# A change to a kernel

A Trainium2 kernel in raw Bass. Each change is traced through the code before it is run; then its result is given, and at the end why.

## The inputs

From the reference program:

~~~python
kernel_name = 'mk_adaln_ffn_d1_seqx_r4_10e621'
~~~

The reference program's inputs, by name, type and shape:

~~~text
x: float32 [8, 256, 1024]
itok_B_1_14: int32 [8]
L0_cond_weight: float32 [16, 1024, 1024]
L0_ffn_gamma: float32 [1024]
L0_ffn_beta: float32 [1024]
L0_ffn_w1: float32 [1024, 1024]
L0_ffn_b1: float32 [1024]
L0_ffn_w3: float32 [1024, 1024]
L0_ffn_b3: float32 [1024]
~~~

## The kernel

This version passes the check below. Parts that the changes do not touch are left out, as marked.

~~~python
from contextlib import ExitStack
import concourse.bass as bass
from concourse import mybir
F32 = mybir.dt.float32
F32R = mybir.dt.float32r
BF16 = mybir.dt.bfloat16
I16 = mybir.dt.int16
I32 = mybir.dt.int32
ALU = mybir.AluOpType
ACT = mybir.ActivationFunctionType
AX_X = mybir.AxisListType.X
P = 128
BLK = 32
BANK = 512
EPS = 1e-5
QMAX = 127.0
SMIN = 1e-8
MAGIC = 12582912.0
def adaln_ffn_kernel(nc, x, ids, weight, gamma, beta, w1, b1, w3, b3, out):
    B, S, D = x.shape
    N_ADAPTERS = weight.shape[0]
    TT = S // P
    KH = D // BANK
    CH = 2
    UNITS = KH * CH
    CB = D // P
    CU = CB // CH
    NQ = P // BLK
    JX = D // NQ
    JQ = JX // CH
    KB = BANK // BLK
    RT = D // P
    PREP = 2 * RT
    PARTS = (range(0, 4), range(4, 8), range(8, 12), range(12, 14), range(14, 16))
    VECTOR_TILE = 12
    WORK_BANKS = 4
    HALVES = 2
    RB = BANK // P
    assert (TT, KH, UNITS) == (2, 2, 4) and CB * S == CU * BANK
    with ExitStack() as ctx:
        def sb(name, shape, dtype):
            return ctx.enter_context(nc.sbuf_tensor(name, shape, dtype))
        def psum(name, shape):
            return ctx.enter_context(nc.psum_tensor(name, shape, F32))
        def sem(name):
            return ctx.enter_context(nc.semaphore(name))
        w_nat = sb("w_nat", [P, 2, KB, JQ], F32)
        w_t = sb("w_t", [P, 2, CU, BANK], F32)
        w_hi = sb("w_hi", [P, UNITS, CU, BANK], F32R)
        w_lo = sb("w_lo", [P, UNITS, CU, BANK], F32R)
        x_hi = sb("x_hi", [P, CB, S], F32R)
        x_lo = sb("x_lo", [P, CB, S], F32R)
# ... lines 53 to 84 left out
        rows_1 = [y[0:1, 0], y[0:1, 1], w_scale_row[0:1, 0], w_scale_row[0:1, 1]]
        y_ps = psum("y_ps", [P, KH, TT, BANK])
        work_ps = psum("work_ps", [P, WORK_BANKS, BANK])
        work_pair = work_ps[:, 2:4, :]
        def transposed(n, dtype):
            return work_ps[:, n, :].bitcast(dtype).rearrange("p (c k) -> p c k", k=P)
        ids_loaded = sem("ids_loaded")
        rows_loaded = sem("rows_loaded")
        x_loaded = sem("x_loaded")
        x_res_loaded = sem("x_res_loaded")
        first_loaded = [sem(f"first_loaded{k}") for k in range(HALVES * (1 + UNITS))]
        first_transposed = sem("first_transposed")
        first_hi_ready = sem("first_hi_ready")
        first_lo_ready = sem("first_lo_ready")
        w_loaded = [sem(f"w_loaded{s}") for s in range(2)]
        prep_loaded = [sem(f"prep_loaded{s}") for s in range(PREP)]
        stored = [sem(f"stored{t}") for t in range(TT)]
        consts_zeroed = sem("consts_zeroed")
        consts_ready = sem("consts_ready")
        act_warmed = sem("act_warmed")
        w_transposed = sem("w_transposed")
        w_hi_ready = sem("w_hi_ready")
        w_lo_ready = sem("w_lo_ready")
        w_used = sem("w_used")
        x_transposed = sem("x_transposed")
# ... lines 110 to 112 left out
        y_done = sem("y_done")
        y_copied = sem("y_copied")
        y_stats = sem("y_stats")
        mean_var_ready = sem("mean_var_ready")
# ... lines 117 to 145 left out
        wq_inv_ready = sem("wq_inv_ready")
        wq_rounded = [sem(f"wq_rounded{part}") for part in range(len(PARTS))]
        wq_transposed = sem("wq_transposed")
        wq_ready = sem("wq_ready")
        wq_ready_last = sem("wq_ready_last")
        rows_ready = sem("rows_ready")
# ... lines 152 to 156 left out
        last_scaled = sem("last_scaled")
        last_out_ready = sem("last_out_ready")
        diag_ready = sem("diag_ready")
        scale_row_done = sem("scale_row_done")
        scale_row_ready = sem("scale_row_ready")
        def is_first(b):
            return isinstance(b, int) and b == 0
        def wait_past(eng, semaphore, count):
            if not (isinstance(count, int) and count <= 0):
                eng.wait_ge(semaphore, count)
        def unit_count(b, u):
            return UNITS * (b - 1) + u + 1
        x_first = o
        w_first = [w_nat[:, n].rearrange("p kb j -> p (kb j)").rearrange("p (rb j) -> p rb j", j=BANK)
                   for n in range(2)]
        def first_step(k):
            item, half = divmod(k, HALVES)
            blocks = slice(2 * half, 2 * half + 2)
            banks = (work_ps[:, blocks], y_ps[:, half], work_ps[:, blocks], y_ps[:, 1], y_ps[:, 0])[item]
            if item > 0:
                return banks, w_hi[:, item - 1, blocks], w_lo[:, item - 1, blocks]
            columns = slice(CU * half, CU * (half + 1))
            return banks.rearrange("p b k -> p (b k)").rearrange("p (c s) -> p c s", s=S), x_hi[:, columns], x_lo[:, columns]
        x_nat = w_nat[:, 0].rearrange("p kb j -> p (kb j)").rearrange("p (sb j) -> p sb j", j=JX)
        x_nat_1 = a[:].rearrange("p t (k j) -> p (t k) j", j=JX)
        x_t, x_t_1 = (w_t[:, n].rearrange("p c k -> p (c k)").rearrange("p (c s) -> p c s", s=S)
                      for n in range(2))
        def is_second(b):
            return isinstance(b, int) and b == 1
        def wait_unit_used(eng, b, u):
            if u % CH == CH - 1:
                wait_past(eng, y_done, UNITS * b + u + 1)
            else:
                wait_past(eng, w_used, KH * b + u // CH + 1)
        block = ctx.enter_context(nc.Block())
        @block.sync
        def _(sp):
            def load_x(b):
                dst = x_nat_1 if is_second(b) else x_nat
                if is_second(b):
                    sp.wait_ge(wq_transposed, TT)
                else:
                    sp.wait_ge(w_transposed, unit_count(b, 0))
                for q in range(NQ):
                    src = x[bass.ds(b, 1), :, q * JX:(q + 1) * JX]
                    sp.dma_start(dst[BLK * q:BLK * (q + 1)], src.rearrange("o (sb s) j -> s (o sb) j", s=BLK)
                                 ).then_inc(x_loaded, 16)
            def load_residual(b):
                if is_first(b):
                    sp.wait_ge(wq_transposed, PREP)
                wait_past(sp, out_ready, TT * b)
                src = x[bass.ds(b, 1)].rearrange("o (t p) d -> p (o t) d", p=P)
                sp.dma_start(x_res[:], src).then_inc(x_res_loaded, 16)
            def load_units(b, units):
                adapter = sp.value_load(ids_sb[0:1, bass.ds(b, 1)], min_val=0, max_val=N_ADAPTERS - 1)
                for u in units:
                    kh, ch = divmod(u, CH)
                    if is_second(b) and u < 2:
                        sp.wait_ge(first_transposed, HALVES * (1 + u + 2 + 1))
                    elif is_second(b) or u != 2:
                        sp.wait_ge(w_transposed, unit_count(b, u) - 2)
                    else:
                        sp.wait_ge(x_transposed, b)
                    for q in range(NQ):
# ... lines 221 to 225 left out
            def load_first_x():
                for half in range(HALVES):
                    cols = slice(half * BANK, (half + 1) * BANK)
                    sp.dma_start(x_first[:, :, cols], x[0, :, cols].rearrange("(t p) j -> p t j", p=P)
                                 ).then_inc(first_loaded[half], 16)
            def load_first_units(units):
                adapter = sp.value_load(ids_sb[0:1, 0:1], min_val=0, max_val=N_ADAPTERS - 1)
                for u in units:
                    kh, ch = divmod(u, CH)
                    if u >= 2:
                        sp.wait_ge(first_transposed, HALVES * (1 + u - 2 + 1))
                    for half in range(HALVES):
                        width = BANK // HALVES
                        j0 = ch * BANK + half * width
                        src = weight[bass.ds(adapter, 1), kh * BANK:(kh + 1) * BANK, j0:j0 + width]
                        sp.dma_start(w_first[u % 2][:, :, half * width:(half + 1) * width],
                                     src.rearrange("o (rb p) j -> p (o rb) j", p=P)
                                     ).then_inc(first_loaded[HALVES * (1 + u) + half], 16)
            def load_prep(tiles):
                for i in tiles:
                    if i == 8:
                        sp.wait_ge(first_transposed, HALVES)
                        sp.wait_ge(rows_ready, 4)
                    wait_past(sp, wq_transposed, (i - 9 if i < 14 else i - 5) if i >= 12 else 0)
                    src = (w1, w3)[i // RT][(i % RT) * P:(i % RT + 1) * P, :]
                    sp.dma_start(prep_slot[i], src).then_inc(prep_loaded[i], 16)
            def store(b):
                for t in range(TT):
                    sp.wait_ge(out_ready, TT * b + t + 1)
                    dst = out[bass.ds(b, 1), t * P:(t + 1) * P, :].rearrange("o p d -> (o p) d")
                    sp.dma_start(dst, o[:, t, :]).then_inc(stored[t], 16)
            def store_last():
                for t in range(TT):
                    for half in range(KH):
                        cols = slice(half * BANK, (half + 1) * BANK)
                        sp.wait_ge(last_out_ready, KH * t + half + 1)
                        sp.dma_start(out[B - 1, t * P:(t + 1) * P, cols], o[:, t, cols]).then_inc(stored[t], 16)
            def iteration(b):
                inside = not isinstance(b, int)
                if inside or b + 1 < B:
                    load_units(b + 1, (0, 1))
                if inside or 2 <= b:
                    store(b - 2)
                load_residual(b - 1)
                if inside or b + 1 < B:
                    load_x(b + 1)
                    load_units(b + 1, (3, 2))
# ... lines 273 to 275 left out
            load_first_units((0, 1))
            for k, src in enumerate((gamma, beta, b1, b3)):
                sp.dma_start(rows_1[k], src.rearrange("(o n) -> o n", o=1)).then_inc(rows_loaded, 16)
            load_prep(range(0, 4))
# ... lines 280 to 298 left out
        def _(pool):
            def normalisers(b):
                mean, variance = (mean_var[:, :, k:k + 1].rearrange("p t o -> p (t o)") for k in (0, 1))
                pool.wait_ge(mean_var_ready, TT * (b + 1))
                pool.tensor_tensor(var_eps[:], variance, eps[:], ALU.add).then_inc(var_eps_ready, 1)
                pool.tensor_tensor(minus_mean[:], mean, minus_one[:], ALU.mult).then_inc(minus_mean_ready, 1)
                pool.wait_ge(var_eps_ready, b + 1)
                wait_past(pool, normed, TT * b)
                pool.tensor_tensor(rstd[:], var_eps[:], minus_half[:], ALU.pow).then_inc(rstd_ready, 1)
                pool.wait_ge(minus_mean_ready, b + 1)
                pool.wait_ge(rstd_ready, b + 1)
                pool.tensor_tensor(shift[:], minus_mean[:], rstd[:], ALU.mult).then_inc(shift_ready, 1)
            def scale_and_shift(f):
                for t in range(TT):
                    n = TT * f + t + 1
                    pool.wait_ge(normed, n)
                    pool.tensor_tensor(y[:, t, :], y[:, t, :], gamma_row, ALU.mult).then_inc(gamma_done, 1)
                    pool.wait_ge(gamma_done, n)
                    pool.tensor_tensor(y[:, t, :], y[:, t, :], beta_row, ALU.add).then_inc(h_ready, 1)
            def finish(f):
                for t in range(TT):
                    n = TT * f + t + 1
                    pool.wait_ge(ffn2_scaled, n)
                    pool.tensor_tensor(o[:, t, :], o[:, t, :], w_scale_row[:, 1, :], ALU.mult
                                       ).then_inc(out_scaled, 1)
                    pool.wait_ge(out_scaled, n)
                    pool.wait_ge(x_b3_ready, n)
                    pool.tensor_tensor(o[:, t, :], o[:, t, :], x_res[:, t, :], ALU.add).then_inc(out_ready, 1)
            def residual(f):
                pool.wait_ge(x_res_loaded, 16 * (f + 1))
                for t in range(TT):
                    pool.tensor_tensor(x_res[:, t, :], x_res[:, t, :], b3_row, ALU.add).then_inc(x_b3_ready, 1)
            def add_b1(f):
                for t in range(TT):
                    pool.wait_ge(ffn1_scaled, KH * (TT * f + t + 1))
                    pool.tensor_tensor(a[:, t, :], a[:, t, :], b1_row, ALU.add).then_inc(ffn1_biased, 1)
            def low_w(b, u):
                n = unit_count(b, u)
                pool.wait_ge(w_hi_ready, n)
                pool.tensor_tensor(w_lo[:, u], w_t[:, u % 2], w_hi[:, u].bitcast(F32), ALU.subtract
                                   ).then_inc(w_lo_ready, 1)
            def round_prep(part):
                pool.wait_ge(wq_inv_ready, part + 1)
                for i in PARTS[part]:
                    pool.tensor_scalar(prep_slot[i], prep_slot[i], wq_inv[:, i:i + 1], magic[:],
                                       ALU.mult, ALU.add).then_inc(wq_rounded[part], 1)
            def diagonal(n):
                pool.wait_ge(wq_scale_ready, (2, len(PARTS))[n])
                if n == 1:
                    pool.wait_ge(x_transposed, 1)
                pool.tensor_tensor(diag[n].rearrange("p (i k) -> p i k", k=P),
                                   ident[:].unsqueeze(1).broadcast_to([P, RT, P]),
                                   wq_scale[:, RT * n:RT * (n + 1)].unsqueeze(2).broadcast_to([P, RT, P]),
                                   ALU.mult).then_inc(diag_ready, 1)
            def iteration(b):
                scale_and_shift(b - 1)
                if not isinstance(b, int) or 2 <= b:
                    finish(b - 2)
                add_b1(b - 1)
                residual(b - 1)
                normalisers(b)
            pool.memset(ident[:], 0.0).then_inc(consts_zeroed, 1)
            pool.memset(ident_16[:], 0.0).then_inc(consts_zeroed, 1)
            pool.memset(ones[:], 1.0).then_inc(consts_ready, 1)
            pool.memset(magic[:], MAGIC).then_inc(consts_ready, 1)
            pool.memset(minus_half[:], -0.5).then_inc(consts_ready, 1)
            pool.memset(minus_one[:], -1.0).then_inc(consts_ready, 1)
            pool.memset(eps[:], EPS).then_inc(consts_ready, 1)
            pool.wait_ge(consts_zeroed, 2)
            for eye in (ident, ident_16):
                pool.affine_select(out=eye[:], in_=eye[:], compare_op=ALU.not_equal, fill=1.0, base=0,
                                   pattern=[[-1, P]], channel_multiplier=1).then_inc(consts_ready, 1)
            pool.wait_ge(consts_ready, 7)
            pool.wait_ge(rows_loaded, 64)
            for k in range(4):
                pool.partition_broadcast(rows[:, k], rows_1[k]).then_inc(rows_ready, 1)
            diagonal(0)
            round_prep(2)
            low_w(1, 0)
            diagonal(1)
            normalisers(0)
            iteration(1)
            with pool.Fori(2, B - 1) as b:
                iteration(b)
            iteration(B - 1)
            finish(B - 2)
            residual(B - 1)
        @block.scalar
        def _(act):
            def split_w(b, u):
                act.wait_ge(w_transposed, unit_count(b, u))
                wait_unit_used(act, b - 1, u)
                act.activation(w_hi[:, u], w_t[:, u % 2], ACT.Copy).then_inc(w_hi_ready, 1)
            def split_first(k):
                banks, hi, lo = first_step(k)
                act.wait_ge(first_transposed, k + 1)
                act.activation(hi, banks, ACT.Copy).then_inc(first_hi_ready, 1)
            def split_x(b):
                act.wait_ge(x_transposed, b)
                act.wait_ge(y_done, UNITS * b)
                act.activation(x_hi[:], x_t, ACT.Copy).then_inc(x_hi_ready, 1)
            def split_x_1(ch):
                half = slice(CU * ch, CU * (ch + 1))
                act.wait_ge(x_transposed, 1)
                if ch == 0:
                    act.wait_ge(w_used, KH)
                else:
                    act.wait_ge(y_done, UNITS)
                act.activation(x_hi[:, half], x_t_1[:, half], ACT.Copy).then_inc(x_hi_ready, 1)
            def copy_y(b, kh):
                for t in range(TT):
                    act.wait_ge(y_done, UNITS * b + TT * kh + t + 1)
                    if kh == 0:
                        wait_past(act, h_transposed, TT * (b - 1) + t + 1)
                    act.activation(y[:, t, kh * BANK:(kh + 1) * BANK], y_ps[:, kh, t, :], ACT.Copy
                                   ).then_inc(y_copied, 1)
            def normalise(b):
                for t in range(TT):
                    act.wait_ge(shift_ready, b + 1)
                    act.wait_ge(y_copied, UNITS * b + TT * (KH - 1) + t + 1)
                    act.activation(y[:, t, :], y[:, t, :], ACT.Identity, scale=rstd[:, t:t + 1],
                                   bias=shift[:, t:t + 1]).then_inc(normed, 1)
            def round_h(f, t):
                act.wait_ge(h_inv_ready, TT * f + t + 1)
                act.activation(y[:, t, :], y[:, t, :], ACT.Identity, scale=h_inv[:, t:t + 1], bias=magic[:]
                               ).then_inc(h_rounded, 1)
            def round_g(f, t):
                act.wait_ge(g_inv_ready, TT * f + t + 1)
                act.activation(a[:, t, :], a[:, t, :], ACT.Identity, scale=g_inv[:, t:t + 1], bias=magic[:]
                               ).then_inc(g_rounded, 1)
            def take_h(f, t):
                act.wait_ge(h_transposed, TT * f + t + 1)
                wait_past(act, ffn2_done, KH * (TT * (f - 1) + t + 1))
                act.activation(q_t[:, t], transposed(t, I16), ACT.Copy
                               ).then_inc(h_t_ready, 1)
            def take_g(f, t):
                act.wait_ge(g_transposed, TT * f + t + 1)
                act.wait_ge(ffn1_done, KH * (TT * f + t + 1))
                act.activation(q_t[:, t], transposed(t, I16), ACT.Copy
                               ).then_inc(g_t_ready, 1)
            def gelu(f, t):
                act.wait_ge(ffn1_biased, TT * f + t + 1)
                act.activation(a[:, t, :], a[:, t, :], ACT.Gelu).then_inc(g_ready, 1)
            def scale_ffn2(f, t):
                act.wait_ge(ffn2_done, KH * (TT * f + t + 1))
                wait_past(act, stored[t], 16 * f)
                act.activation(o[:, t, :].rearrange("p (h k) -> p h k", k=BANK), y_ps[:, t], ACT.Identity,
                               scale=g_scale[:, t:t + 1]).then_inc(ffn2_scaled, 1)
            def round_prep(part):
                act.wait_ge(wq_inv_ready, part + 1)
                for i in PARTS[part]:
                    act.activation(prep_slot[i], prep_slot[i], ACT.Identity, scale=wq_inv[:, i:i + 1], bias=magic[:]
                                   ).then_inc(wq_rounded[part], 1)
            def take_prep(tiles):
                for i in tiles:
                    act.wait_ge(wq_transposed, i + 1)
                    act.activation(w_q[i // RT][:, :, (i % RT) * P:(i % RT + 1) * P], transposed(i % WORK_BANKS, I16), ACT.Copy).then_inc(wq_ready, 1)
            def take_scale_row(n):
                act.wait_ge(scale_row_done, n + 1)
                act.activation(w_scale_row[:, n, :].rearrange("p (h k) -> p h k", k=BANK), (y_ps[:, 1], work_pair)[n], ACT.Copy
                               ).then_inc(scale_row_ready, 1)
            def iteration(b):
                last = isinstance(b, int) and b == B - 1
                f = b - 1
                split_w(b, 2)
                if is_first(f):
                    for n in range(2):
                        take_scale_row(n)
                round_h(f, 0)
                take_h(f, 0)
                split_w(b, 3)
                round_h(f, 1)
                copy_y(b, 0)
                take_h(f, 1)
                if not last:
                    split_w(b + 1, 0)
                gelu(f, 0)
                if not last:
                    split_w(b + 1, 1)
                round_g(f, 0)
                gelu(f, 1)
                round_g(f, 1)
                take_g(f, 0)
                copy_y(b, 1)
                if not last:
                    split_x(b + 1)
                take_g(f, 1)
                scale_ffn2(f, 0)
                if not last:
                    normalise(b)
                scale_ffn2(f, 1)
            def last_ffn():
                def gelu_half(t, half):
                    part = a[:, t, half * BANK:(half + 1) * BANK]
                    act.wait_ge(last_biased, KH * t + half + 1)
                    act.activation(part, part, ACT.Gelu).then_inc(last_gelu_done, 1)
                f = B - 1
                for t in range(TT):
                    take_h(f, t)
                for half in range(KH):
                    gelu_half(0, half)
                round_g(f, 0)
                gelu_half(1, 0)
                take_g(f, 0)
                gelu_half(1, 1)
                take_g(f, 1)
            act.wait_ge(consts_ready, 7)
            act.activation(act_warm[:], magic[:], ACT.Gelu).then_inc(act_warmed, 1)
            for k in range(HALVES * 3):
                split_first(k)
            round_prep(0)
            for k in range(HALVES * 3, HALVES * 4):
                split_first(k)
            take_prep(PARTS[0])
            act.wait_ge(rows_ready, 4)
            copy_y(0, 0)
            split_first(HALVES * 4)
            round_prep(1)
            split_first(HALVES * 4 + 1)
            take_prep(PARTS[1])
            split_x_1(0)
            split_w(1, 0)
            take_prep(PARTS[2])
            copy_y(0, 1)
            split_x_1(1)
            split_w(1, 1)
            normalise(0)
            iteration(1)
            with act.Fori(2, B - 1) as b:
                iteration(b)
            iteration(B - 1)
            last_ffn()
        @block.vector
        def _(dve):
            def transpose_w(b, u):
                n = unit_count(b, u)
                dve.wait_ge(w_loaded[u % 2], 16 * NQ * (2 * (b - 1) + u // 2 + 1))
                wait_past(dve, w_lo_ready, n - 2)
                if u == (1 if is_second(b) else 2):
                    dve.wait_ge(x_lo_ready, b + 1)
                dve.transpose(w_t[:, u % 2].rearrange("p c (kb s) -> p kb c s", s=BLK),
                              w_nat[:, u % 2].rearrange("p kb (c r) -> p kb c r", r=BLK)
                              ).then_inc(w_transposed, 1)
            def low_w(b, u):
                dve.wait_ge(w_hi_ready, unit_count(b, u))
                dve.tensor_tensor(w_lo[:, u], w_t[:, u % 2], w_hi[:, u].bitcast(F32), ALU.subtract
                                  ).then_inc(w_lo_ready, 1)
            def low_first(k):
                banks, hi, lo = first_step(k)
                dve.wait_ge(first_hi_ready, k + 1)
                dve.tensor_tensor(lo, banks, hi.bitcast(F32), ALU.subtract).then_inc(first_lo_ready, 1)
            def transpose_x(b):
                dve.wait_ge(x_loaded, 16 * NQ * b)
                second = is_second(b)
                if not second:
                    dve.wait_ge(w_lo_ready, unit_count(b, 0))
                dst, src = (x_t_1, x_nat_1) if second else (x_t, x_nat)
                dve.transpose(dst.rearrange("p c (sb s) -> p sb c s", s=BLK),
                              src.rearrange("p sb (c r) -> p sb c r", r=BLK)).then_inc(x_transposed, 1)
            def low_x(b):
                dve.wait_ge(x_hi_ready, b + 1)
                dve.tensor_tensor(x_lo[:], x_t, x_hi[:].bitcast(F32), ALU.subtract).then_inc(x_lo_ready, 1)
            def low_x_1(ch):
                half = slice(CU * ch, CU * (ch + 1))
                dve.wait_ge(x_hi_ready, ch + 1)
                dve.tensor_tensor(x_lo[:, half], x_t_1[:, half], x_hi[:, half].bitcast(F32), ALU.subtract
                                  ).then_inc(x_lo_ready, 1)
            def statistics(b, kh):
                for t in range(TT):
                    dve.wait_ge(y_copied, UNITS * b + TT * kh + t + 1)
                    if kh == 0:
                        wait_past(dve, mean_var_ready, TT * (b - 1) + t + 1)
                    dve.bn_stats(stats[:, t, kh, :], y[:, t, kh * BANK:(kh + 1) * BANK]).then_inc(y_stats, 1)
            def mean_and_variance(b):
                dve.wait_ge(consts_ready, 7)
                dve.wait_ge(y_stats, UNITS * b + UNITS)
                wait_past(dve, shift_ready, b)
                for t in range(TT):
                    dve.bn_aggr(mean_var[:, t, :], stats[:, t].rearrange("p h s -> p (h s)")
                                ).then_inc(mean_var_ready, 1)
            def scales(maximum, scale, inverse, n, max_n, max_ready, scale_ready, inv_ready):
                dve.wait_ge(max_ready, max_n)
                dve.tensor_scalar(scale, maximum, 1.0 / QMAX, SMIN, ALU.mult, ALU.max).then_inc(scale_ready, 1)
                dve.wait_ge(scale_ready, n)
                dve.reciprocal(inverse, scale).then_inc(inv_ready, 1)
            def scales_h(f, t):
                dve.wait_ge(h_ready, TT * f + t + 1)
                dve.tensor_reduce(h_max[:, t:t + 1], y[:, t, :], AX_X, ALU.max, apply_absolute_value=True
                                  ).then_inc(h_max_ready, 1)
                n = TT * f + t + 1
                scales(h_max[:, t:t + 1], h_scale[:, t:t + 1], h_inv[:, t:t + 1], n, n,
                       h_max_ready, h_scale_ready, h_inv_ready)
            def scales_g(f, t):
                dve.wait_ge(g_ready, TT * f + t + 1)
                dve.tensor_reduce(g_max[:, t:t + 1], a[:, t, :], AX_X, ALU.max, apply_absolute_value=True
                                  ).then_inc(g_max_ready, 1)
                n = TT * f + t + 1
                scales(g_max[:, t:t + 1], g_scale[:, t:t + 1], g_inv[:, t:t + 1], n, n,
                       g_max_ready, g_scale_ready, g_inv_ready)
            def scales_prep(part):
                tiles = PARTS[part]
                for i in tiles:
                    dve.wait_ge(prep_loaded[i], 16)
                    dve.tensor_reduce(wq_max[:, i:i + 1], prep_slot[i], AX_X, ALU.max, apply_absolute_value=True
                                      ).then_inc(wq_max_ready, 1)
                columns = slice(tiles[0], tiles[-1] + 1)
                scales(wq_max[:, columns], wq_scale[:, columns], wq_inv[:, columns], part + 1, tiles[-1] + 1,
                       wq_max_ready, wq_scale_ready, wq_inv_ready)
            def round_prep(part):
                dve.wait_ge(wq_inv_ready, part + 1)
                for i in PARTS[part]:
                    dve.tensor_scalar(prep_slot[i], prep_slot[i], wq_inv[:, i:i + 1], magic[:],
                                      ALU.mult, ALU.add).then_inc(wq_rounded[part], 1)
            def take_prep(tiles):
                for i in tiles:
                    dve.wait_ge(wq_transposed, i + 1)
                    dve.tensor_copy(w_q[i // RT][:, :, (i % RT) * P:(i % RT + 1) * P],
                                    transposed(i % WORK_BANKS, I16)).then_inc(wq_ready_last, 1)
            def rescale1(f, t):
                ps = y_ps[:, 1] if t == 0 else work_pair
                if is_first(f):
                    dve.wait_ge(scale_row_ready, 2)
                for half in range(KH):
                    cols = slice(half * BANK, (half + 1) * BANK)
                    dve.wait_ge(ffn1_done, KH * (TT * f + t) + half + 1)
                    dve.scalar_tensor_tensor(a[:, t, cols], ps[:, half, :], h_scale[:, t:t + 1],
                                             w_scale_row[:, 0, cols], ALU.mult, ALU.mult
                                             ).then_inc(ffn1_scaled, 1)
            def iteration(b):
                last = isinstance(b, int) and b == B - 1
                f = b - 1
                transpose_w(b, 2)
                scales_h(f, 0)
                low_w(b, 2)
                transpose_w(b, 3)
                scales_h(f, 1)
                low_w(b, 3)
                statistics(b, 0)
                if not last:
                    transpose_w(b + 1, 0)
                rescale1(f, 0)
                if not last:
                    transpose_w(b + 1, 1)
                rescale1(f, 1)
                scales_g(f, 0)
                if not last:
                    low_w(b + 1, 0)
                scales_g(f, 1)
                if not last:
                    transpose_x(b + 1)
                    low_w(b + 1, 1)
                statistics(b, 1)
                mean_and_variance(b)
                if not last:
                    low_x(b + 1)
            def last_ffn():
                f = B - 1
                def cols(half):
                    return slice(half * BANK, (half + 1) * BANK)
                def rescale_and_bias(t):
                    for half in range(KH):
                        n = KH * t + half + 1
                        part = a[:, t, cols(half)]
                        ps = y_ps[:, 1] if t == 0 else work_pair
                        dve.wait_ge(ffn1_done, KH * TT * f + n)
                        dve.scalar_tensor_tensor(part, ps[:, half, :], h_scale[:, t:t + 1],
                                                 w_scale_row[:, 0, cols(half)], ALU.mult, ALU.mult
                                                 ).then_inc(ffn1_scaled, 1)
                        dve.wait_ge(ffn1_scaled, KH * TT * f + n)
                        dve.tensor_tensor(part, part, b1_row[:, cols(half)], ALU.add).then_inc(last_biased, 1)
                def scales_of_halves(t):
                    for half in range(KH):
                        dve.wait_ge(last_gelu_done, KH * t + half + 1)
                        dve.tensor_reduce(g_half_max[:, t, half:half + 1], a[:, t, cols(half)], AX_X, ALU.max,
                                          apply_absolute_value=True).then_inc(g_half_max_ready, 1)
                    dve.wait_ge(g_half_max_ready, KH * (t + 1))
                    dve.tensor_tensor(g_max[:, t:t + 1], g_half_max[:, t, 0:1], g_half_max[:, t, 1:2], ALU.max
                                      ).then_inc(g_max_ready, 1)
                    n = TT * f + t + 1
                    scales(g_max[:, t:t + 1], g_scale[:, t:t + 1], g_inv[:, t:t + 1], n, n,
                           g_max_ready, g_scale_ready, g_inv_ready)
                for t in range(TT):
                    dve.wait_ge(mean_var_ready, TT * f + t + 1)
                    dve.scalar_tensor_tensor(y[:, t, :], y[:, t, :], mean_var[:, t, 0:1], gamma_row,
                                             ALU.subtract, ALU.mult).then_inc(last_gamma_done, 1)
                    dve.wait_ge(last_gamma_done, t + 1)
                    dve.wait_ge(rstd_ready, B)
# ... lines 686 to 698 left out
                for t in range(TT):
                    dve.wait_ge(stored[t], 16 * f)
                    dve.wait_ge(x_b3_ready, TT * f + t + 1)
                    for half in range(KH):
                        part = o[:, t, cols(half)]
                        dve.wait_ge(ffn2_done, KH * (TT * f + t) + half + 1)
                        dve.scalar_tensor_tensor(part, y_ps[:, t, half, :], g_scale[:, t:t + 1],
                                                 w_scale_row[:, 1, cols(half)], ALU.mult, ALU.mult
                                                 ).then_inc(last_scaled, 1)
                        dve.wait_ge(last_scaled, KH * t + half + 1)
                        dve.tensor_tensor(part, part, x_res[:, t, cols(half)], ALU.add
                                          ).then_inc(last_out_ready, 1)
            for k in range(HALVES * 3):
                low_first(k)
            scales_prep(0)
            for k in range(HALVES * 3, HALVES * 4):
                low_first(k)
            scales_prep(1)
            for k in range(HALVES * 4, HALVES * 5):
                low_first(k)
            statistics(0, 0)
            scales_prep(2)
            transpose_x(1)
            transpose_w(1, 0)
            low_x_1(0)
            scales_prep(3)
            dve.wait_ge(consts_ready, 7)
            round_prep(3)
            statistics(0, 1)
            mean_and_variance(0)
            low_x_1(1)
            transpose_w(1, 1)
            scales_prep(4)
            round_prep(4)
            dve.wait_ge(w_lo_ready, 1)
            low_w(1, 1)
            take_prep(range(VECTOR_TILE, PREP))
            iteration(1)
            with dve.Fori(2, B - 1) as b:
                iteration(b)
            iteration(B - 1)
            last_ffn()
        @block.tensor
        def _(pe):
            def adapter_unit(b, u, t):
                kh, ch = divmod(u, CH)
                for c in range(CU):
                    tokens = slice(t * P, (t + 1) * P)
                    hi, lo = x_hi[:, CU * ch + c, tokens], x_lo[:, CU * ch + c, tokens]
                    begin, end = ch == 0 and c == 0, ch == CH - 1 and c == CU - 1
                    ps = y_ps[:, kh, t, :]
                    pe.matmul(ps, hi, w_hi[:, u, c], start=begin, stop=False)
                    pe.matmul(ps, hi, w_lo[:, u, c], start=False, stop=False)
                    last = pe.matmul(ps, lo, w_hi[:, u, c], start=False, stop=end)
                if ch == CH - 1:
                    last.then_inc(y_done, 1)
                elif t == TT - 1:
                    last.then_inc(w_used, 1)
            def transpose_tile(src, n, done):
                halves = src.bitcast(BF16).rearrange("p (k two) -> p k two", two=2)[:, :, 0]
                blocks = transposed(n, BF16)
                for c in range(CB):
                    last = pe.transpose(blocks[:, c, :], halves[:, c * P:(c + 1) * P], ident_16[:])
                last.then_inc(done, 1)
            def ffn_half(t, w, ps, half, done):
                for c in range(CB):
                    last = pe.matmul(ps[:, half, :], q_t[:, t, c, :], w[:, c, half * BANK:(half + 1) * BANK],
                                     start=c == 0, stop=c == CB - 1)
                last.then_inc(done, 1)
            def transpose_h(f, t):
                pe.wait_ge(h_rounded, TT * f + t + 1)
                transpose_tile(y[:, t, :], t, h_transposed)
            def transpose_g(f, t):
                pe.wait_ge(g_rounded, TT * f + t + 1)
                transpose_tile(a[:, t, :], t, g_transposed)
            def transpose_first(k):
                item, half = divmod(k, HALVES)
                pe.wait_ge(first_loaded[k], 16)
                banks = first_step(k)[0]
                if item == 2:
                    pe.wait_ge(first_lo_ready, half + 1)
                elif item == 3:
                    pe.wait_ge(first_lo_ready, k if half else HALVES * 2)
                elif item == 4:
                    if half:
                        pe.wait_ge(first_lo_ready, k)
                    else:
                        pe.wait_ge(y_copied, TT)
                for n in range(2):
                    c = 2 * half + n
                    for r in range(RB):
                        if item == 0:
                            dst, t = banks[:, 2 * n + r // TT, (r % TT) * P:(r % TT + 1) * P], r % TT
                            block = 2 * c + r // TT
                            src = x_first[:, t, block * P:(block + 1) * P]
                        else:
                            dst = banks[:, n, r * P:(r + 1) * P]
                            src = w_first[(item - 1) % 2][:, r, c * P:(c + 1) * P]
                        last = pe.transpose(dst, src, ident[:])
                last.then_inc(first_transposed, 1)
            def prepare(part):
                for n, i in enumerate(PARTS[part]):
                    pe.wait_ge(wq_rounded[part], n + 1)
                    if i < WORK_BANKS:
                        pe.wait_ge(first_lo_ready, HALVES * 3)
                    else:
                        pe.wait_ge(wq_ready, i + 1 - WORK_BANKS)
                    transpose_tile(prep_slot[i], i % WORK_BANKS, wq_transposed)
            def scale_row(n):
                pe.wait_ge(diag_ready, n + 1)
                for half in range(KH):
                    last = pe.matmul((y_ps[:, 1], work_pair)[n][:, half, :], ones[:], diag[n][:, half * BANK:(half + 1) * BANK],
                                     start=True, stop=True)
                last.then_inc(scale_row_done, 1)
            def adapter_waits(b, u):
                pe.wait_ge(w_lo_ready, unit_count(b, u))
                if is_second(b) and u < 2:
                    pe.wait_ge(x_lo_ready, u + 1)
                if u == 0:
                    if is_second(b):
                        pe.wait_ge(first_lo_ready, HALVES * (1 + UNITS))
                    else:
                        pe.wait_ge(x_lo_ready, b + 1)
                        wait_past(pe, ffn2_scaled, TT * (b - 2) + 1)
                elif u == 2:
                    wait_past(pe, ffn1_scaled, KH * (TT * (b - 1) + 1))
            def iteration(b):
                f = b - 1
                adapter_waits(b, 0)
                adapter_unit(b, 0, 0)
                adapter_unit(b, 0, 1)
                if is_second(b):
                    prepare(3)
                adapter_waits(b, 1)
                adapter_unit(b, 1, 0)
                if is_second(b):
                    prepare(4)
                    pe.wait_ge(y_copied, UNITS)
                    scale_row(0)
                    pe.wait_ge(wq_ready, VECTOR_TILE)
                    pe.wait_ge(wq_ready_last, PREP - VECTOR_TILE)
                    scale_row(1)
                transpose_h(f, 0)
                adapter_unit(b, 1, 1)
                if is_first(f):
                    pe.wait_ge(scale_row_ready, 2)
                pe.wait_ge(y_copied, UNITS * (f + 1))
                wait_past(pe, ffn2_scaled, TT * f)
                pe.wait_ge(h_t_ready, TT * f + 1)
                ffn_half(0, w_q[0], y_ps[:, 1], 0, ffn1_done)
                transpose_h(f, 1)
                ffn_half(0, w_q[0], y_ps[:, 1], 1, ffn1_done)
                pe.wait_ge(h_t_ready, TT * f + 2)
                for half in range(KH):
                    ffn_half(1, w_q[0], work_pair, half, ffn1_done)
                adapter_waits(b, 2)
                adapter_unit(b, 2, 0)
                adapter_unit(b, 2, 1)
                adapter_waits(b, 3)
                adapter_unit(b, 3, 0)
                transpose_g(f, 0)
                adapter_unit(b, 3, 1)
                transpose_g(f, 1)
                pe.wait_ge(y_copied, UNITS * b + TT)
                pe.wait_ge(g_t_ready, TT * f + 1)
                for half in range(KH):
                    ffn_half(0, w_q[1], y_ps[:, 0], half, ffn2_done)
                pe.wait_ge(g_t_ready, TT * f + 2)
                pe.wait_ge(y_copied, UNITS * (b + 1))
                for half in range(KH):
                    ffn_half(1, w_q[1], y_ps[:, 1], half, ffn2_done)
            def last_ffn():
                f = B - 1
# ... lines 872 to 874 left out
                for half in range(KH):
                    ffn_half(0, w_q[0], y_ps[:, 1], half, ffn1_done)
                transpose_h(f, 1)
                pe.wait_ge(h_t_ready, TT * f + 2)
                for half in range(KH):
                    ffn_half(1, w_q[0], work_pair, half, ffn1_done)
                transpose_g(f, 0)
                pe.wait_ge(g_t_ready, TT * f + 1)
                for half in range(KH):
                    ffn_half(0, w_q[1], y_ps[:, 0], half, ffn2_done)
                pe.wait_ge(last_rounded, 1)
                transpose_tile(a[:, 1, :], 1, g_transposed)
                pe.wait_ge(g_t_ready, TT * f + 2)
                for half in range(KH):
                    ffn_half(1, w_q[1], y_ps[:, 1], half, ffn2_done)
            def first_unit(u):
                pe.wait_ge(first_lo_ready, HALVES * (2 + u))
                for t in range(TT):
                    adapter_unit(0, u, t)
            pe.wait_ge(consts_ready, 7)
            for k in range(HALVES * 3):
                transpose_first(k)
            first_unit(0)
            transpose_first(HALVES * 3)
            first_unit(1)
            transpose_first(HALVES * 3 + 1)
            prepare(0)
            first_unit(2)
            transpose_first(HALVES * 4)
            prepare(1)
            transpose_first(HALVES * 4 + 1)
            first_unit(3)
            prepare(2)
            iteration(1)
            with pe.Fori(2, B - 1) as b:
                iteration(b)
            iteration(B - 1)
            last_ffn()
_INPUTS = ("x", "itok_B_1_14", "L0_cond_weight", "L0_ffn_gamma", "L0_ffn_beta",
           "L0_ffn_w1", "L0_ffn_b1", "L0_ffn_w3", "L0_ffn_b3")
def kernel(**inputs):
    import numpy as np
    import concourse.bacc as bacc
    from concourse.bass_utils import run_bass_kernel_spmd
    nc = bacc.Bacc("TRN2", target_bir_lowering=False, num_devices=1)
    arrays, args = {}, []
    for name in _INPUTS:
        array = np.ascontiguousarray(inputs[name])
        arrays[f"in_{name}"] = array
        args.append(nc.dram_tensor(f"in_{name}", array.shape, mybir.dt.from_np(array.dtype),
                                   kind="ExternalInput").ap())
    out = nc.dram_tensor("out", arrays["in_x"].shape, F32, kind="ExternalOutput").ap()
# ... lines 927 to 929 left out
~~~

## The check

Each version is built for the chip and then run in the instruction-level simulator with its race detector on. The run must end, and the outputs must be finite and agree with the reference within bounds. A version can fail by a data race, a semaphore race, a deadlock, NaN or inf, wrong values, a read of memory that it has not written, or a refusal by the build. The simulator fills memory that was never written with NaN and refuses most reads of bytes that still belong to an earlier tile. The race detector takes semaphore waits and drains, with what follows from them, as order. Queue order serves between TensorE's matmuls and transposes, except in the row-tile case below; on another engine it does not order a compute instruction's write after an earlier compute instruction's read, whatever the distance. It also counts as data races, when nothing orders them, two engines on one PSUM bank and 32-partition quadrant, reads included; two matmuls from different row tiles of one tiling mode into one bank and quadrant; and two Pool instructions in which different Q7 cores both read or both write the same 16 partitions, the cores being counted from each operand's start partition. A wait on an engine's compute instruction covers its earlier compute instructions. Most reads of SBUF or PSUM bytes last written under another tensor's name are refused, padding included.

## Change 1, to the kernel above

~~~diff
--- before.py
+++ after.py
@@ -172,7 +172,8 @@
         def first_step(k):
             item, half = divmod(k, HALVES)
             blocks = slice(2 * half, 2 * half + 2)
-            banks = (work_ps[:, blocks], y_ps[:, half], work_ps[:, blocks], y_ps[:, 1], y_ps[:, 0])[item]
+            banks = (work_ps[:, blocks], y_ps[:, half], work_ps[:, blocks],
+                     (y_ps[:, 1], work_ps[:, 2:4])[half], (y_ps[:, 0], work_ps[:, 0:2])[half])[item]
             if item > 0:
                 return banks, w_hi[:, item - 1, blocks], w_lo[:, item - 1, blocks]
             columns = slice(CU * half, CU * (half + 1))
@@ -332,11 +333,6 @@
                 for t in range(TT):
                     pool.wait_ge(ffn1_scaled, KH * (TT * f + t + 1))
                     pool.tensor_tensor(a[:, t, :], a[:, t, :], b1_row, ALU.add).then_inc(ffn1_biased, 1)
-            def low_w(b, u):
-                n = unit_count(b, u)
-                pool.wait_ge(w_hi_ready, n)
-                pool.tensor_tensor(w_lo[:, u], w_t[:, u % 2], w_hi[:, u].bitcast(F32), ALU.subtract
-                                   ).then_inc(w_lo_ready, 1)
             def round_prep(part):
                 pool.wait_ge(wq_inv_ready, part + 1)
                 for i in PARTS[part]:
@@ -374,9 +370,9 @@
                 pool.partition_broadcast(rows[:, k], rows_1[k]).then_inc(rows_ready, 1)
             diagonal(0)
             round_prep(2)
-            low_w(1, 0)
+            normalisers(0)
+            round_prep(3)
             diagonal(1)
-            normalisers(0)
             iteration(1)
             with pool.Fori(2, B - 1) as b:
                 iteration(b)
@@ -506,23 +502,24 @@
             act.activation(act_warm[:], magic[:], ACT.Gelu).then_inc(act_warmed, 1)
             for k in range(HALVES * 3):
                 split_first(k)
-            round_prep(0)
             for k in range(HALVES * 3, HALVES * 4):
                 split_first(k)
-            take_prep(PARTS[0])
+            round_prep(0)
             act.wait_ge(rows_ready, 4)
             copy_y(0, 0)
-            split_first(HALVES * 4)
+            take_prep(PARTS[0])
+            for k in range(HALVES * 4, HALVES * 5):
+                split_first(k)
             round_prep(1)
-            split_first(HALVES * 4 + 1)
-            take_prep(PARTS[1])
+            take_prep(PARTS[1][:2])
             split_x_1(0)
             split_w(1, 0)
-            take_prep(PARTS[2])
             copy_y(0, 1)
             split_x_1(1)
+            take_prep(PARTS[1][2:])
             split_w(1, 1)
             normalise(0)
+            take_prep(PARTS[2])
             iteration(1)
             with act.Fori(2, B - 1) as b:
                 iteration(b)
@@ -714,24 +711,23 @@
             for k in range(HALVES * 3, HALVES * 4):
                 low_first(k)
             scales_prep(1)
+            statistics(0, 0)
             for k in range(HALVES * 4, HALVES * 5):
                 low_first(k)
-            statistics(0, 0)
             scales_prep(2)
             transpose_x(1)
             transpose_w(1, 0)
             low_x_1(0)
-            scales_prep(3)
-            dve.wait_ge(consts_ready, 7)
-            round_prep(3)
+            low_w(1, 0)
+            low_x_1(1)
+            transpose_w(1, 1)
             statistics(0, 1)
             mean_and_variance(0)
-            low_x_1(1)
-            transpose_w(1, 1)
+            scales_prep(3)
+            low_w(1, 1)
             scales_prep(4)
+            dve.wait_ge(consts_ready, 7)
             round_prep(4)
-            dve.wait_ge(w_lo_ready, 1)
-            low_w(1, 1)
             take_prep(range(VECTOR_TILE, PREP))
             iteration(1)
             with dve.Fori(2, B - 1) as b:
@@ -778,12 +774,11 @@
                 if item == 2:
                     pe.wait_ge(first_lo_ready, half + 1)
                 elif item == 3:
-                    pe.wait_ge(first_lo_ready, k if half else HALVES * 2)
+                    pe.wait_ge(first_lo_ready, HALVES * 3 if half else HALVES * 2)
+                elif item == 4 and half:
+                    pe.wait_ge(wq_ready, 2)
                 elif item == 4:
-                    if half:
-                        pe.wait_ge(first_lo_ready, k)
-                    else:
-                        pe.wait_ge(y_copied, TT)
+                    pe.wait_ge(y_copied, TT)
                 for n in range(2):
                     c = 2 * half + n
                     for r in range(RB):
@@ -796,11 +791,11 @@
                             src = w_first[(item - 1) % 2][:, r, c * P:(c + 1) * P]
                         last = pe.transpose(dst, src, ident[:])
                 last.then_inc(first_transposed, 1)
-            def prepare(part):
-                for n, i in enumerate(PARTS[part]):
-                    pe.wait_ge(wq_rounded[part], n + 1)
-                    if i < WORK_BANKS:
-                        pe.wait_ge(first_lo_ready, HALVES * 3)
+            def prepare(part, tiles=None):
+                for i in tiles or PARTS[part]:
+                    pe.wait_ge(wq_rounded[part], i - PARTS[part][0] + 1)
+                    if i < 6:
+                        pe.wait_ge(first_lo_ready, HALVES * (3 + i // 2))
                     else:
                         pe.wait_ge(wq_ready, i + 1 - WORK_BANKS)
                     transpose_tile(prep_slot[i], i % WORK_BANKS, wq_transposed)
@@ -827,11 +822,10 @@
                 adapter_waits(b, 0)
                 adapter_unit(b, 0, 0)
                 adapter_unit(b, 0, 1)
-                if is_second(b):
-                    prepare(3)
                 adapter_waits(b, 1)
                 adapter_unit(b, 1, 0)
                 if is_second(b):
+                    prepare(3)
                     prepare(4)
                     pe.wait_ge(y_copied, UNITS)
                     scale_row(0)
@@ -895,15 +889,18 @@
             for k in range(HALVES * 3):
                 transpose_first(k)
             first_unit(0)
-            transpose_first(HALVES * 3)
+            for k in range(HALVES * 3, HALVES * 4):
+                transpose_first(k)
             first_unit(1)
-            transpose_first(HALVES * 3 + 1)
             prepare(0)
-            first_unit(2)
-            transpose_first(HALVES * 4)
-            prepare(1)
-            transpose_first(HALVES * 4 + 1)
+            pe.wait_ge(first_lo_ready, HALVES * 4)
+            adapter_unit(0, 2, 0)
+            for k in range(HALVES * 4, HALVES * 5):
+                transpose_first(k)
+            adapter_unit(0, 2, 1)
+            prepare(1, PARTS[1][:2])
             first_unit(3)
+            prepare(1, PARTS[1][2:])
             prepare(2)
             iteration(1)
             with pe.Fori(2, B - 1) as b:
~~~

### Trace

1. The diff, hunk by hunk.
 - `first_step`: item 3 half 1 moves from y_ps[:,1] to work banks 2,3; item 4 half 1 from y_ps[:,0] to work banks 0,1.
 - Pool: `low_w(1, 0)` goes; the order becomes diagonal(0), round_prep(2), normalisers(0), round_prep(3), diagonal(1).
 - Scalar: the order of round_prep(0), take_prep, copy_y and split_first changes.
 - Vector: statistics(0,0) earlier; low_w(1,0) added; round_prep(3) leaves; low_x_1(1) and transpose_w(1,1) earlier.
 - PE: waits of `transpose_first`, `prepare` with tiles, prepare(3) later, new start order.

2. PSUM banks. PE order: first k=0..5, unit 0, k=6, k=7, unit 1, prepare(0) tiles 0-3 on work 0-3, unit (2, t=0), k=8, k=9, unit (2, t=1), prepare tiles 4,5, unit 3, tiles 6,7, prepare(2) tiles 8-11. Unit 0 and 1 write y_ps[:,0]; units 2 and 3 write y_ps[:,1].
 k=6 takes y_ps[:,1], previously item 1 half 1 (k=3). It waits first_lo_ready >= 4, so k=3 is read by Vector, and Scalar before it. k=7 takes work 2,3, last holding k=5; wait is 6, which covers k=5.

3. k=8 takes y_ps[:,0] and waits y_copied >= 2: the Scalar copies of kh 0. Scalar's copy_y(0,0) precedes take_prep(PARTS[0]) and waits y_done >= 1, 2 from unit 1. Vector reads y in SBUF. k=9 takes work 0,1 and waits wq_ready >= 2, so tiles 0 and 1 are taken. Closed.

4. Prepare tiles. i=0,1: first_lo_ready >= 6: work 0,1 last held k=4; fine. i=2,3: HALVES*4 = 8 covers k=7 on work 2,3. i=4,5: value 10 covers k=9 on work 0,1. i=6,7: wq_ready >= 3, 4, tiles 2,3 taken from work 2,3. i=8: wq_ready >= 5, and so on to tile 11: 8. Each is the earlier tile on that bank. Tiles 12-15: wq_ready >= 9..12.

5. Does unit (2,0) clash with k=6 on y_ps[:,1]? Its wait is first_lo_ready >= 8, covering k=6. Unit (2,0) writes y_ps[:,1,0], bank 0 of that half; unit (2,1) the other. No first transposition lies in y_ps[:,1] after k=6. Does an open accumulation matter? Unit (2,0) ends with stop False on bank (1,0); k=8 goes to y_ps[:,0], k=9 to work banks. Nothing clears bank (1,0) before unit 3. first_unit(3) waits first_lo_ready >= 10.

6. w_hi for u=2 comes from item 3 (k=6,7), u=3 from item 4. Unit 1 uses item 2, with wait 6. Good.

7. Scalar sequence against waits: split k=0..5; k=6,7 need first_transposed 7, 8, issued before prepare(0). round_prep(0) needs wq_inv_ready 1; Vector runs scales_prep(0) after low k=5 and before low k=6. copy_y(0,0) needs rows_ready 4 and y_done 2. take_prep(0-3). PE: tiles 0-3 need wq_rounded, given. Splits 8,9: PE k=9 needs wq_ready 2, given by take_prep before. round_prep(1): Vector scales_prep(1) comes before low k=8. take tiles 4,5: PE needs first_lo_ready 10; Vector reaches it after statistics(0,0) on y_copied 2. Good.

8. Scalar then split_x_1(0): x_transposed 1 and w_used >= 2 (units 0 and 2). transpose_x(1) needs x_loaded 64; load waits wq_transposed >= 2, done. It follows scales_prep(2), needing prep_loaded 8..11. The tile 8 load waits rows_ready 4 and first_transposed 2. x_nat_1 is the view of `a`; are prep tiles 0,1 there? The load waits only tiles 0 and 1 transposed, unchanged. Completion of wq_transposed 2 still means tiles 0,1 read.

9. split_w(1,0) needs w_transposed 1: transpose_w(1,0) precedes low_x_1(0) on Vector. wait_unit_used(0,0): w_used >= 1. Load w_nat slot 0 for second waits first_transposed >= 2*(1+0+2+1) = 8; slot 1 for 10. Item 3 is in w_first[0] and k=7 is count 8; item 4 in w_first[1], count 10. w_t slot 1 is x_t_1? x_t_1 is w_t[:,1]; transpose_w(1,1) waits x_lo_ready >= 2 for is_second, provided by low_x_1(1) just before it.

10. low_x_1(1) waits x_hi_ready 2, from split_x_1(1) after copy_y(0,1) on Scalar. That copy waits y_done 3, 4 from unit 3, with no Vector dependence beyond first_lo_ready 10. split_x_1(1) waits x_transposed and y_done 4. Vector before it runs low_w(1,0), needing w_hi_ready 1, which Scalar issues before copy_y(0,1). No cycle.
 w_lo slot 0 overwritten by Vector low_w(1,0) while PE unit 0 reads: w_hi_ready 1 follows w_used 1, so ordered.

11. w_hi[:,1] at split_w(1,1): wait y_done >= 2. Scalar then takes tiles 6,7 before it: PE emits tiles 6,7 after unit 3 with wq_ready 3,4. Fine. Then prepare(2) on PE: tile 8 needs wq_rounded[2] from Pool round_prep(2), wq_inv_ready 3, met by scales_prep(2). wq_ready 5..8 need takes 4-7: done without PE further. Then take_prep(PARTS[2]) after normalise(0).

12. normalise(0) needs shift_ready 1: Pool normalisers(0) needs mean_var_ready 2, Vector mean_and_variance after statistics(0,1), after transpose_w(1,1). transpose_w(1,1) needs w_loaded[1] at 64 and x_lo 2. Is the SP queue blocked? load_prep for tiles 12, 13 waits wq_transposed 3, 4; tiles 14, 15 wait i-5 = 9, 10. Tile 9 and 10 transpositions (indices 8, 9) need only Pool round_prep(2), with takes of 4,5. No dependence on later loads. Is the SP order between load_x and the prep loads hidden? Yes, those lines are left out, but wq_transposed 9 and 10 are reachable without loads that could follow, since takes 4,5 precede split_x_1(0), and tile 8 needs only wq_ready 5. However PE program order puts unit 3, tiles 6,7 before tile 8, and none of these needs x or weight of batch 1. So any SP order after prep tile 11 passes.

13. Does mean_and_variance need consts_ready 7? It has its own wait. scales_prep(3) has no constants. Pool round_prep(3) after normalisers(0): wq_inv_ready 4 from scales_prep(3), after mean_and_variance; no cycle. It reads magic, produced on Pool and already waited. Vector round_prep(4) waits consts.

14. diagonal(1) waits wq_scale_ready 5 and x_transposed 1. Vector low_w(1,1) needs w_hi_ready 2, split_w(1,1), which precedes normalise(0). Good. diag[1] location is hidden; it was written before with the same wait, and scales_prep(4) still follows transpose_x(1). But diag[n] might share w_nat or prep bytes that another access now uses; round_prep(3) and scales_prep(3) moved. diagonal(0) is unmoved. If diag[1] overlaid `a` or a prep slot, x_transposed 1 frees x_nat_1, i.e. `a`. Its readers, writers then are rescale1, gated by scale_row_ready 2.

15. Same-semaphore order. w_lo_ready: formerly Pool 1 then Vector 2; now both Vector, so `dve.wait_ge(w_lo_ready, 1)` is needless. PE adapter_waits(1,0) needs 1, fine. transpose_w(1,2) later waits n-2 = 1 of w_lo_ready, which on slot 0 is the Vector's own. transpose_w(1,1): n-2 = 0, no wait. wq_rounded[3] now only from Pool; wq_scale_ready from Vector only. first_hi/lo single-engine. wq_ready Scalar 12 tiles, in order.

16. transpose_w(1,0) writes w_t slot 0; iteration(1) transpose_w(1,2) overwrites it after w_lo_ready 1: w_hi read came before. load_units(1,(3,2)) waits w_transposed 1 (u=3: 4-2 = 2) and x_transposed or is_second: u=2 gives 1. These are unaffected.

17. PE prepare(3) now sits after unit (1,1,0): tile 12 needs wq_ready 9, Scalar take 8 after normalise(0). adapter_waits(1,1) needs w_lo_ready 2, Vector, before round_prep(4); x_lo 2. Tiles 12-15 need wq_rounded[3], [4]. Vector round_prep(4) needs scales_prep(4), prep 14,15 loaded on wq_transposed 9,10: done in prepare(2). Vector take_prep(12..) waits wq_transposed 13. No cycle. Tile 12 in bank 0 waits wq_ready 9; tile 15 waits 12, all Scalar, before iteration(1).
 unit (1,0,*) rewrites y_ps[:,0]: adapter_waits(1,0) waits first_lo_ready 10, which covers k=8's reads. y_copied of batch 0 came at k=8's wait.

18. scale_row(0) in y_ps[:,1]: y_copied 4 waited. scale_row(1) in work 2,3: wq_ready 12 and wq_ready_last 4. transpose_h(0,0) to work 0: tile 12's take is covered. h_rounded needs scales_h(0,0), gated by h_ready from Pool scale_and_shift, after diagonal(1). Pool diagonal(1) does not wait for PE. iteration(1) Scalar: split_w(1,2) waits y_done 0*.. w_used >= 2; take_scale_row waits PE, which waits nothing from Scalar past take_prep. Good.

19. Vector statistics(0,0) between scales_prep(1) and low k=8: needs y_copied 1,2. Scalar copy_y needs rows_ready 4, Pool: rows_loaded 64, independent. y could alias the rows_1 row 0; copy still waits rows_ready 4. SP tile 8+ loads wait rows_ready too. scales_prep(1) needs prep 4-7: their SP load is hidden, but comes with first units 2,3, whose waits are first_transposed 4 and 6, reached by PE early. If prep 4-7 lay behind the load of unit 3 (first_transposed 6), still reached. normalise(0) writes y in place after statistics; shift_ready follows. But y's prep aliases: could prep tiles lie in y? The tile-8 wait on rows_ready suggests some slots in w_scale_row or other rows; the copy into y at (0,0) now precedes take_prep(0) but its old position was also before tiles 4-7 were rounded, so tiles in y are excluded for 4 and above; for tiles 0-3, all were transposed before. Now PE prepare(0) may run after copy_y. rows_1[0] lies in y[0:1,0], loaded before load_prep(0-3) and broadcast later, so tiles 0-3 cannot lie in y there.

20. Weighing. Every bank reuse has a covering wait, and no cross-engine cycle appears. The riskiest new access is k=9 into work 0,1, closed by `pe.wait_ge(wq_ready, 2)`; next is tiles 2,3 after k=7, closed by `HALVES * (3 + i // 2)`. The residual risk lies in hidden slot placement. The forecast is a pass.

Verdict before the run: it passes the check (chance of passing: 83 in 100).

### Result

The version passed the check.

## Why change 1 passed

A near version deadlocked:

~~~text
DeadlockException: Deadlock detected!
simulate(): machine quiescent with 11 timeline(s) still parked — deadlock:
  Core 0: DVE waits for an instruction of its own.
  The program has branches, so an instruction said to be still to come may never run.
  Core 0: DVE is stuck at I-1171 (StreamTranspose, kernel.py:536): x_lo_ready (Sem146) is 1 and must be >= 2. DVE I-1181 (TensorTensor, kernel.py:561) would add 1, but comes 6 instructions after this wait, on the same engine; 2 more instructions would add to it.
[cut]
~~~

From that version to this one:

~~~diff
--- before.py
+++ after.py
@@ -720,8 +720,8 @@
             low_x_1(0)
             low_w(1, 0)
+            low_x_1(1)
             transpose_w(1, 1)
             statistics(0, 1)
             mean_and_variance(0)
-            low_x_1(1)
             scales_prep(3)
             low_w(1, 1)
~~~

The place most easily broken is Vector's start order around `w_t[:, 1]`. `x_t_1` is a view of `w_t[:, 1]`, and `transpose_w(1, 1)` overwrites it, so the code makes that transpose wait: `if u == (1 if is_second(b) else 2): dve.wait_ge(x_lo_ready, b + 1)`, which is 2 for b = 1. `low_x_1(0)` and `low_x_1(1)` each add 1, both on Vector. The passing version issues `low_x_1(1)` directly before `transpose_w(1, 1)`, so the second increment is already on its way.

The near version put `low_x_1(1)` after `mean_and_variance(0)`, behind the wait. Its message says so: DVE I-1171 (StreamTranspose) finds `x_lo_ready` at 1 and needs 2, while I-1181 (TensorTensor), on the same engine, comes 6 instructions later. An engine cannot pass its own wait, so that is a certain deadlock. The rule comes from the code's counts, and the message confirms it.

Moving `low_x_1(1)` forward closes no new cycle. It needs `x_hi_ready` 2 from `split_x_1(1)`, which waits for unit 3 through `y_done` 4. Unit 3 needs `first_lo_ready` 10, which Vector has already issued. Scalar's earlier `split_w(1, 0)` needs `transpose_w(1, 0)`, also already issued, and `w_used` 1 from unit 0.

On a chip. No chip run of this version is shown, and a pass in the simulator leaves that open.

The trace in hindsight. The forecast was right. Step 9 decided it, naming `low_x_1(1)` "just before" the transpose and the wait of 2; step 10 shows that its producer chain has no cycle. Step 20 ranked other accesses as riskiest, yet these steps had closed this one.

Step 12 is false in "any SP order after prep tile 11 passes": `load_residual(0)` waits `wq_transposed` 16, so placed before the loads of tiles 12 to 15 it would hang. The true order stands in left-out lines. Step 18's "Pool diagonal(1) does not wait for PE" holds only for its direct waits: `wq_scale_ready` 5 needs tiles 14 and 15 loaded, and those loads wait for `wq_transposed` 9 and 10 from PE, which `prepare(2)` gives earlier, so no cycle follows.

Steps 8, 12, 14 and 19 lean on unseen slot placement or SP order. The pass settles those doubts for the simulator only. The bank waits recount correctly: 6 for k=7, `wq_ready` 2 for k=9, 8 and 10 for tiles 2 to 5.

To carry over. When work is reordered on one engine, check each wait on a semaphore that the same engine increments: count the increments issued before it in program order. Then trace the moved instruction's own waits through the other engines for a cycle.
